# A change to a kernel

A Trainium2 kernel in raw Bass. Each change is traced through the code before it is run; then its result is given, and at the end why.

## The inputs

The reference program's inputs, by name, type and shape:

~~~text
x: float32 [8, 256, 128]
cond_64: float32 [8, 64]
mask_BxS_bf1: bool [8, 256]
L0_cond_g_norm: float32 [128]
L0_cond_Wq: float32 [128, 1024]
L0_cond_Wkv: float32 [128, 128]
L0_cond_q_scale: float32 [64]
L0_cond_k_scale: float32 [64]
L0_cond_null_attn_bias: float32 [16]
L0_cond_w0: float32 [1, 128]
L0_cond_b0: float32 [128]
L0_cond_g0: float32 [128]
L0_cond_w1: float32 [128, 128]
L0_cond_b1: float32 [128]
L0_cond_g1: float32 [128]
L0_cond_w2: float32 [128, 16]
L0_cond_b2: float32 [16]
L0_cond_Wout: float32 [1024, 128]
L0_cond_g_out: float32 [128]
L0_ffn_clip_x: float32 [1]
L0_ffn_clip_down: float32 [1]
L0_ffn_w_gate: float32 [352, 128]
L0_ffn_w_up: float32 [352, 128]
L0_ffn_w_down: float32 [128, 352]
~~~

## The kernel

This version passes the check below. Parts that the changes do not touch are left out, as marked.

~~~python
from contextlib import ExitStack
import concourse.bass as bass
from concourse import mybir
F32 = mybir.dt.float32
F32R = mybir.dt.float32r
BF16 = mybir.dt.bfloat16
I8 = mybir.dt.int8
I32 = mybir.dt.int32
U8 = mybir.dt.uint8
ALU = mybir.AluOpType
ACT = mybir.ActivationFunctionType
AX = mybir.AxisListType
P = 128
B, N, C = 8, 256, 128
H, D = 16, 64
HP = H // 2
I = 352
IT = -(-I // P)
IL = I - (IT - 1) * P
SCALE = 8.0
EPS = 1e-5
QMAX = 127.0
# ... lines 23 to 26 left out
BW = N + 1
# ... lines 28 to 32 left out
    def __init__(self, b, parity, h, kind="loop"):
        self.b, self.parity, self.h, self.kind = b, parity, h, kind
# ... lines 35 to 45 left out
def held(eng, sem, value, passed):
    eng.wait_ge(sem, value)
    eng.sem_inc(passed, 1)
# ... lines 49 to 60 left out
def build(nc, x, cond, mask, g_norm, Wq, Wkv, q_scale, k_scale, null_bias, w0, b0, g0, w1, b1, g1, w2, b2,
          Wout, g_out, clip_x, clip_down, w_gate, w_up, w_down, out):
    table_dram = nc.dram_tensor("relative_table", [H, TABW], F32, kind="Internal")
    with ExitStack() as ctx:
        def sb(name, shape, dt=F32):
            return ctx.enter_context(nc.sbuf_tensor(name, shape, dt))
        def sem(name):
            return ctx.enter_context(nc.semaphore(name))
        ident = sb("ident", [P, P])
        identb = sb("identb", [P, P], BF16)
        neghalf = sb("neghalf", [P, 16])
        X = sb("X", [P, 2 * B, C])
        gcol = sb("gcol", [P, 1])
        wq = sb("wq", [P, H * D])
        wkv = sb("wkv", [P, 2 * D])
        wout = sb("wout", [P, HP, C])
        gout = sb("gout", [P, 1])
# ... lines 78 to 81 left out
        vcol = sb("vcol", [P, 1])
        vnull = sb("vnull", [P, HP, H])
        unull = sb("unull", [H, C])
        nb = sb("nb", [P, H])
        mask_u = sb("mask_u", [1, B * N], U8)
        mrow = sb("mrow", [P, B, KEYS], BF16)
        ones_row = sb("ones_row", [P, P], BF16)
        bias = sb("bias", [P, H, BW])
        w0b, b0b, g0b, b1b, g1b = (sb(n, [P, C]) for n in ("w0b", "b0b", "g0b", "b1b", "g1b"))
        w1s = sb("w1s", [P, C])
        w2s = sb("w2s", [P, H])
        b2c = sb("b2c", [H, 1])
# ... lines 94 to 102 left out
        wrow = sb("wrow", [P, 3, IT, P])
        wmax = sb("wmax", [P, 3, IT])
        wsc = sb("wsc", [P, 3, IT])
        winv = sb("winv", [P, 3, IT])
        wint = sb("wint", [P, 3, IT, P], I8)
        wintb = sb("wintb", [P, 3, IT, P], BF16)
        wT = sb("wT", [P, 3, IT, P], BF16)
        clips = sb("clips", [P, 2])
        sig = sb("sig", [P, 2])
        sdrow = sb("sdrow", [P, C])
# ... lines 113 to 115 left out
        xn = sb("xn", [P, 2, C])
        xT = [sb(f"xT{i}", [P, N]) for i in range(2)]
        xTr = sb("xTr", [P, N])
        kv = sb("kv", [P, 2, 2 * D])
        val = [sb(f"val{i}", [P, 2, D]) for i in range(2)]
        ksq = sb("ksq", [P, 2, D])
        kn2 = sb("kn2", [P, 2])
        rk = sb("rk", [P, 2])
        kz = sb("kz", [P, 2, 2 * P])
# ... lines 125 to 132 stand in the diff
        score = sb("score", [P, 4, KEYS])
        negmax = sb("negmax", [P, 2, H, 2])
        rowsum = sb("rowsum", [P, 2, H, 2])
        rrow = sb("rrow", [P, 2, H, 2])
        prob = sb("prob", [P, 2, H, KEYS])
        pT = sb("pT", [P, 4, 3 * P])
        oT = sb("oT", [P, 2, HP, N])
        pnT = sb("pnT", [H, N])
# ... lines 141 to 156 left out
        hqb = bias[:, :, :].rearrange("p h n -> p (h n)")[:, 0:2 * IT * words].bitcast(BF16)\
# ... lines 158 to 161 left out
        res = spare[:, IT * B * N:(IT + 1) * B * N].rearrange("p (t c) -> p t c", c=C)
        hmax = sb("hmax", [P, IT, 4])
        sds = sb("sds", [P, C])
        bank = [ctx.enter_context(nc.psum_tensor(f"bank{i}", [P, 512], F32)) for i in range(8)]
# ... lines 166 to 175 stand in the diff
        mask_ready = sem("mask_ready")
        mlp_v, mlp_a, mlp_t, mlp_p = sem("mlp_v"), sem("mlp_a"), sem("mlp_t"), sem("mlp_p")
        null_v, null_p, null_t, null_a = sem("null_v"), sem("null_p"), sem("null_t"), sem("null_a")
        w_v, w_p, w_t, w_a, ffn_w = sem("w_v"), sem("w_p"), sem("w_t"), sem("w_a"), sem("ffn_w")
        x_stat, x_aggr, x_eps, x_rstd, x_norm = (sem(n) for n in ("x_stat", "x_aggr", "x_eps", "x_rstd", "x_norm"))
        xT_done, xT_ready, kv_done, kv_ready = (sem(n) for n in ("xT_done", "xT_ready", "kv_done", "kv_ready"))
        k_n2, k_clamp, k_rk, kz_ready, kT_done, kT_hi, kT_lo = (sem(n) for n in (
            "k_n2", "k_clamp", "k_rk", "kz_ready", "kT_done", "kT_hi", "kT_lo"))
        q_done, q_sq, q_n2, q_clamp, q_rq, q_norm, qT_done, qT_hi, qT_lo = (sem(n) for n in (
            "q_done", "q_sq", "q_n2", "q_clamp", "q_rq", "q_norm", "qT_done", "qT_hi", "qT_lo"))
        s_done, scored, exped, inverted, normed = (sem(n) for n in (
            "s_done", "scored", "exped", "inverted", "normed"))
        pT_done, pT_ready, o_done, oT_ready = (sem(n) for n in ("pT_done", "pT_ready", "o_done", "oT_ready"))
        n_done, n_ready, y_done, y_stat, y_aggr, y_eps, y_rstd, y_norm, yT_done, yT_ready, y_max = (sem(n) for n in (
            "n_done", "n_ready", "y_done", "y_stat", "y_aggr", "y_eps", "y_rstd", "y_norm", "yT_done", "yT_ready",
            "y_max"))
        f_v, f_p, f_a, xq_ready, gu_done, gate_ready, h_ready, hmax_ready, hq_ready, down_done, res_ready = (
            sem(n) for n in ("f_v", "f_p", "f_a", "xq_ready", "gu_done", "gate_ready", "h_ready", "hmax_ready",
                             "hq_ready", "down_done", "res_ready"))
        dve_passed, pool_passed = sem("dve_passed"), sem("pool_passed")
        x8, scaled, v_ready = sem("x8"), sem("scaled"), sem("v_ready")
        x_dram = x.rearrange("b (t p) c -> p (b t) c", p=P)
        out_dram = out.rearrange("b (t p) c -> p (b t) c", p=P)
        def row(v):
            return v.partition_broadcast(P)
        def col(v):
            return v.rearrange("(p a) -> p a", a=1)
        block = ctx.enter_context(nc.Block())
        @block.sync
        def _(sp):
            sp.dma_start(X[:, 0:2, :], x_dram[:, 0:2, :]).then_inc(ld_x0, 16)
# ... lines 207 to 226 stand in the diff
            sp.wait_ge(stored, 16 * 4)
        @block.gpsimd
        def _(pool):
            pool.memset(ident[:, :], 0.0).then_inc(consts, 1)
            pool.memset(neghalf[:, :], -0.5).then_inc(consts, 1)
            pool.iota(pos_i[:, :], pattern=[[P, 2]], base=0, channel_multiplier=1).then_inc(iota_done, 1)
            pool.wait_ge(consts, 2)
            pool.affine_select(out=ident[:, :], in_=ident[:, :], compare_op=ALU.not_equal, fill=1.0, base=0,
                               pattern=[[-1, P]], channel_multiplier=1).then_inc(consts, 1)
            pool.memset(kz[:, :, :], 0.0).then_inc(consts, 1)
            pool.memset(table[:, 0:P - 1], NEG).then_inc(consts, 1)
            pool.memset(mrow[:, :, :], 0.0).then_inc(consts, 1)
            pool.memset(ones_row[:, :], 0.0).then_inc(consts, 1)
# ... lines 240 to 254 stand in the diff
                    pool.tensor_scalar(src, src, EPS, 1.0, ALU.add, ALU.mult).then_inc(clamped, 1)
                else:
                    pool.tensor_scalar(src, src, 1e-24, None, ALU.max).then_inc(clamped, 1)
                pool.wait_ge(clamped, n + 1)
                pool.tensor_tensor(dst, src, neghalf[:, 0:width], ALU.pow).then_inc(done, 1)
            def x_power(n):
# ... lines 261 to 268 stand in the diff
                pool.wait_ge(mlp_v, 3 + 4 * layer)
# ... lines 270 to 283 stand in the diff
                    if s.h == 1:
                        x_power(n)
# ... lines 286 to 292 stand in the diff
                    g, par, h = head
                    held(pool, inverted, g + 1, pool_passed)
                    for t, cols in ((1, slice(0, N + 1)), (0, slice(KEYS1, KEYS1 + P + 1))):
                        pool.tensor_scalar(prob[:, par, h, cols], prob[:, par, h, cols], rrow[:, par, h, t:t + 1],
                                           1.0, ALU.mult, ALU.mult).then_inc(normed, 1)
            over_batches(pool, step)
            for k in range(2):
                pool.wait_ge(f_v, 1 + 4 * k)
                pool.partition_all_reduce(gmax[:, k:k + 1], amax[:, k:k + 1], P,
# ... lines 302 to 309 stand in the diff
                act.copy(xT[par][:, :], misc[:, 0:N]).then_inc(xT_ready, 1)
                act.copy(xTr[:, :], misc[:, 0:N][:, ::-1]).then_inc(xT_ready, 1)
            def kv_evac(n):
                act.wait_ge(kv_done, n + 1)
                act.copy(kv[:, :, :], misc[:, N:2 * N].rearrange("p (t c) -> p t c", t=2)).then_inc(kv_ready, 1)
            def v_copy(n, par):
                if not isinstance(n, int) or n > 1:
                    act.wait_ge(o_done, HP * (n - 1))
                act.wait_ge(kv_ready, n + 1)
                act.copy(val[par][:, :, :], kv[:, :, D:2 * D]).then_inc(v_ready, 1)
            def kT_evac_hi(n, par):
                act.wait_ge(kT_done, n + 1)
# ... lines 322 to 331 stand in the diff
                         qT_ps[:, :].rearrange("p (k i) -> p k i", k=4)).then_inc(qT_hi, 1)
            def mlp_silu(layer):
                act.wait_ge(mlp_v, 5 + 4 * layer)
                act.activation(hid[:, :, :], hidn[:, :, :], ACT.Silu).then_inc(mlp_a, 1)
                act.wait_ge(mlp_t, 2 * layer + 1)
# ... lines 337 to 361 stand in the diff
                    for t, cols in ((1, slice(0, N + 1)), (0, slice(KEYS1, KEYS1 + P + 1))):
                        act.wait_ge(scored, 2 * g + (1 if t else 2))
                        act.activation(prob[:, par, h, cols], score[:, h % 4, cols], ACT.Exp, scale=-1.0,
                                       bias=negmax[:, par, h, t:t + 1],
                                       accum_out=rowsum[:, par, h, t:t + 1]).then_inc(exped, 1)
                if head := s.head(L_EVAC):
# ... lines 368 to 372 left out
                    act.copy(pT[:, h % 4, :], trans_ps[h % 2][:, 0:3 * P]).then_inc(pT_ready, 1)
                if s.next:
# ... lines 375 to 377 left out
                    if s.h == 3:
                        kv_evac(n)
                    if s.h == 6:
                        kT_evac_hi(n, par)
# ... lines 382 to 391 stand in the diff
                    act.copy(pnT[:, :], misc[0:H, N:2 * N]).then_inc(n_ready, 1)
            over_batches(act, step)
            for k in range(4):
                for f in range(IT):
# ... lines 396 to 401 left out
                    act.activation(gate[:, n % 2, :], gate_ps[f][:, :], ACT.Silu,
                                   scale=sgu[:, 0, f:f + 1]).then_inc(gate_ready, 1)
            for f in range(IT):
                act.wait_ge(f_v, 8 + f)
                act.copy(hqb[:, f, :], hq[:, f, :]).then_inc(hq_ready, 1)
        @block.tensor
        def _(pe):
# ... lines 409 to 413 left out
            def kv_make(n):
                pe.wait_ge(xT_ready, 2 * (n + 1))
                for t in range(2):
                    last = pe.matmul(misc[:, N + t * P:N + t * P + P], xTr[:, t * P:t * P + P], wkv[:, :],
                                     start=True, stop=True)
                last.then_inc(kv_done, 1)
            def kT_make(n):
                pe.wait_ge(kz_ready, n + 1)
                for a in range(2):
                    for t in range(2):
# ... lines 424 to 435 stand in the diff
                if not isinstance(c, int) or c > 0:
                    pe.wait_ge(qT_lo, c)
                for k in range(4):
                    last = pe.transpose(qT_ps[:, k * P:k * P + P], qn[:, 2 * k:2 * k + 2, :].rearrange("p a d -> p (a d)"),
                                        ident[:, :])
                last.then_inc(qT_done, 1)
            def mlp_turn(layer):
                pe.wait_ge(mlp_a, 2 * layer + 1)
                for t in range(2):
# ... lines 445 to 485 stand in the diff
                    ps = score_ps[s.h % 2]
# ... lines 487 to 493 stand in the diff
                    for t, c0, c1 in ((1, 0, KEYS1), (0, KEYS1, KEYS)):
                        for qq, kk in ((qTh, kTh), (qTh, kTl), (qTl, kTh)):
                            last = pe.matmul(ps[:, c0:c1], qq[s.parity][:, k, t * P:t * P + P],
                                             kk[s.parity][:, a, c0:c1], start=False, stop=qq is qTl,
# ... lines 498 to 507 left out
                if s.h % 2 and (head := s.head(L_VAL)):
# ... lines 509 to 513 left out
                    if not isinstance(pair, int) or pair > 0:
                        pe.wait_ge(oT_ready, pair)
                    for blk, c0, c1, i0 in ((1, 0, N, 0), (0, N, N + P, P)):
                        for a in range(2):
                            last = pe.matmul(val_ps[a * D:a * D + D, i0:N], val[par][:, blk, :],
# ... lines 519 to 524 stand in the diff
                        if not isinstance(n, int):
                            pe.wait_ge(yT_ready, n - 1)
                        xT_make(n)
                    if s.h == 3:
                        kv_make(n)
# ... lines 530 to 536 stand in the diff
                    m, par = s.prev
                    if s.h == 9:
                        if s.next:
                            pe.wait_ge(kT_lo, 2 * (s.b + 2))
                        else:
                            pe.wait_ge(yT_ready, m + 1)
                        for t, at in ((0, KEYS1), (1, 0)):
                            last = pe.transpose(misc[0:H, N + t * P:N + t * P + P], prob[:, par, :, at], ident[:, :])
                        last.then_inc(n_done, 1)
                    if s.h == 10:
                        pe.wait_ge(n_ready, m + 1)
                        pe.wait_ge(oT_ready, HP * (m + 1))
# ... lines 549 to 581 left out
        def _(dve):
            def x_stats(n):
                for t in range(2):
                    dve.bn_stats(stat[:, t, :], X[:, 2 * n + t, :]).then_inc(x_stat, 1)
# ... lines 586 to 588 left out
            def x_normalise(n):
                dve.wait_ge(x_rstd, n + 1)
                dve.wait_ge(x_aggr, 2 * (n + 1))
                for t in range(2):
                    dve.tensor_scalar(xn[:, t, :], X[:, 2 * n + t, :], mv[:, t, 0:1], rstd[:, t:t + 1],
                                      ALU.subtract, ALU.mult).then_inc(x_norm, 1)
            def k_norm2(n):
                dve.wait_ge(kv_ready, n + 1)
                for t in range(2):
                    dve.tensor_tensor_reduce(ksq[:, t, :], kv[:, t, 0:D], kv[:, t, 0:D], 1.0, 0.0,
                                             ALU.mult, ALU.add, kn2[:, t:t + 1]).then_inc(k_n2, 1)
            def k_scale_out(src, t):
                dst = kz[:, t, :].rearrange("p (a r) -> p a r", r=D)[:, 0::3, :]
                return dve.scalar_tensor_tensor(dst, src.unsqueeze(1).broadcast_to([P, 2, D]), rk[:, t:t + 1],
                                                qks[:, :].unsqueeze(1).broadcast_to([P, 2, D]), ALU.mult, ALU.mult)
            def k_normalise(n):
                dve.wait_ge(k_rk, n + 1)
                for t in range(2):
                    last = k_scale_out(kv[:, t, 0:D], t)
                last.then_inc(kz_ready, 1)
            def kT_evac_lo(n, par):
                dve.wait_ge(kT_hi, 2 * (n + 1))
                keysT = misc[:, :].rearrange("p (a k) -> p a k", a=2)
# ... lines 612 to 626 stand in the diff
                dve.tensor_tensor(qTl[par][dst], qT_ps[:, :].rearrange("p (k i) -> p k i", k=4),
                                  qTh[par][dst].bitcast(F32), ALU.subtract).then_inc(qT_lo, 1)
            def mlp_norm(k, g):
                layer = k // 4
                dve.wait_ge(mlp_v, k)
                for t in range(2):
                    last = dve.bn_stats(mst[:, t, :], hid[:, t, :])
                last.then_inc(w_v, 1)
                dve.wait_ge(w_v, layer + 1)
                for t in range(2):
                    last = dve.bn_aggr(mmv[:, t, :], mst[:, t, :])
                last.then_inc(mlp_v, 1)
                dve.wait_ge(mlp_p, 2 * layer + 2)
                for t in range(2):
                    last = dve.tensor_scalar(hidn[:, t, :], hid[:, t, :], mmv[:, t, 0:1], mrs[:, t:t + 1],
                                             ALU.subtract, ALU.mult)
                last.then_inc(mlp_v, 1)
                dve.wait_ge(mlp_v, k + 2)
                dve.tensor_tensor(hidn[:, :, :], hidn[:, :, :], g[:, :].unsqueeze(1).broadcast_to([P, 2, C]),
                                  ALU.mult).then_inc(mlp_v, 1)
# ... lines 647 to 656 stand in the diff
            dve.wait_ge(ld_proj, 16 * 6)
            dve.tensor_scalar(wkv[:, :], wkv[:, :], gcol[:, 0:1], None, ALU.mult).then_inc(proj_ready, 1)
# ... lines 659 to 675 stand in the diff
            for par, at, w in NULLS:
# ... lines 677 to 731 stand in the diff
                        dve.tensor_tensor_reduce(score[:, slot, c0:c0 + w], ps[:, c0:c0 + w], bias[:, s.h, 0:w],
                                                 -1.0, -3.0 * NEG, ALU.add, ALU.min,
                                                 negmax[:, par, s.h, t:t + 1]).then_inc(scored, 1)
                if head := s.head(L_RECIP):
                    g, par, h = head
                    dve.wait_ge(exped, 2 * g + 2)
                    dve.reciprocal(rrow[:, par, h, :], rowsum[:, par, h, :]).then_inc(inverted, 1)
                if s.h % 2 == 0 and (head := s.head(L_OUT)):
                    g, par, h = head
                    pair = s.pair(L_OUT)
                    dve.wait_ge(o_done, pair + 1)
                    dve.tensor_copy(oT[:, par, h // 2, :], val_ps[:, 0:N]).then_inc(oT_ready, 1)
# ... lines 744 to 749 stand in the diff
                    if s.h == 4:
                        k_norm2(n)
                    if s.h == 5:
                        k_normalise(n)
# ... lines 754 to 765 stand in the diff
                        dve.wait_ge(y_done, m + 1)
                        for t in range(2):
                            dve.bn_stats(ost[:, t, :], misc[:, t * P:t * P + P]).then_inc(y_stat, 1)
                        held(dve, y_stat, 2 * (m + 1), dve_passed)
                        for t in range(2):
                            dve.bn_aggr(omv[:, t, :], ost[:, t, :]).then_inc(y_aggr, 1)
                    if s.h == 12:
                        dve.wait_ge(y_rstd, m + 1)
                        for t in range(2):
                            dve.tensor_scalar(yn[:, t, :], misc[:, t * P:t * P + P], omv[:, t, 0:1], ors[:, t:t + 1],
                                              ALU.subtract, ALU.mult).then_inc(y_norm, 1)
                    if s.h == 14:
                        dve.wait_ge(yT_done, m + 1)
                        dve.tensor_scalar(yT[:, bass.ds(m * N, N)], misc[:, 0:N], gout[:, 0:1], None, ALU.mult)\
                           .then_inc(yT_ready, 1)
                        dve.wait_ge(yT_ready, m + 2)
                        dve.tensor_reduce(ymax[:, bass.ds(m, 1)], yT[:, bass.ds(m * N, N)], AX.X, ALU.max,
                                          apply_absolute_value=True).then_inc(y_max, 1)
            over_batches(dve, step)
            def scales(k):
                dve.wait_ge(f_p, k + 1)
                dve.scalar_tensor_tensor(asc[:, k:k + 1], sig[:, k:k + 1], 1.0 / QMAX, gmax[:, k:k + 1], ALU.mult,
                                         ALU.mult).then_inc(f_v, 1)
                dve.wait_ge(f_v, 2 + 4 * k)
                dve.reciprocal(ainv[:, k:k + 1], asc[:, k:k + 1]).then_inc(f_v, 1)
                dve.wait_ge(f_v, 3 + 4 * k)
            def h_absmax(n):
                k, f = n // IT, n % IT
                dve.wait_ge(h_ready, n + 1)
                dve.tensor_reduce(hmax[:, f, k:k + 1], hT[:, f, 512 * k:512 * k + 512], AX.X, ALU.max,
                                  apply_absolute_value=True).then_inc(hmax_ready, 1)
            dve.wait_ge(y_max, B)
            dve.tensor_reduce(amax[:, 0:1], ymax[:, :], AX.X, ALU.max).then_inc(f_v, 1)
            scales(0)
            dve.tensor_scalar(sgu[:, :, :], wsc[:, 0:2, :], asc[:, 0:1], None, ALU.mult).then_inc(f_v, 1)
            for k in range(4):
                cols = slice(512 * k, 512 * k + 512)
                dve.tensor_scalar(xq[:, cols], yT[:, cols], ainv[:, 0:1], None, ALU.mult).then_inc(x8, 1)
# ... lines 804 to 807 left out
            for k in range(4):
                for f in range(IT):
                    n = k * IT + f
                    dve.wait_ge(gate_ready, n + 1)
                    dve.scalar_tensor_tensor(hT[:, f, 512 * k:512 * k + 512], up_ps[f][:, :], sgu[:, 1, f:f + 1],
                                             gate[:, n % 2, :], ALU.mult, ALU.mult).then_inc(h_ready, 1)
# ... lines 814 to 853 left out
~~~

## The check

Each version is built for the chip and then run in the instruction-level simulator with its race detector on. The run must end, and the outputs must be finite and agree with the reference within bounds. A version can fail by a data race, a semaphore race, a deadlock, NaN or inf, wrong values, a read of memory that it has not written, or a refusal by the build. The simulator fills memory that was never written with NaN and refuses most reads of bytes that still belong to an earlier tile.

## Change 1, to the kernel above

~~~diff
--- before.py
+++ after.py
@@ -125,8 +125,8 @@
         kTh = [sb(f"kTh{i}", [P, 2, KEYS], F32R) for i in range(2)]
         kTl = [sb(f"kTl{i}", [P, 2, KEYS], F32R) for i in range(2)]
         sq = sb("sq", [P, 8, D])
-        qn2 = sb("qn2", [P, 8])
-        rq = sb("rq", [P, 8])
+        qn2 = sb("qn2", [P, 4, 8])
+        rq = sb("rq", [P, 4, 8])
         qn = sb("qn", [P, 8, D])
         qTh = [sb(f"qTh{i}", [P, HP, N], F32R) for i in range(2)]
         qTl = [sb(f"qTl{i}", [P, HP, N], F32R) for i in range(2)]
@@ -166,10 +166,11 @@
         score_ps, trans_ps = bank[0:2], bank[2:4]
         val_ps, q_ps, qT_ps, misc = bank[4], bank[5], bank[6], bank[7]
         gate_ps, up_ps, down_ps = bank[0:3], bank[3:6], bank[6:8]
-        w_ps = [bank[i] for i in (0, 1, 4)]
-        ld_x0, ld_x, ld_proj, ld_mlp, ld_misc, ld_ffn = (sem(n) for n in (
-            "ld_x0", "ld_x", "ld_proj", "ld_mlp", "ld_misc", "ld_ffn"))
-        table_out, ld_bias, stored = sem("table_out"), sem("ld_bias"), sem("stored")
+        q_ps0 = [bank[i] for i in (5, 2, 3, 4)]
+        ld_x0, ld_x, ld_proj, ld_mlp0, ld_mlp, ld_rows, ld_misc, ld_wout, ld_ffn = (sem(n) for n in (
+            "ld_x0", "ld_x", "ld_proj", "ld_mlp0", "ld_mlp", "ld_rows", "ld_misc", "ld_wout", "ld_ffn"))
+        table_out, stored = sem("table_out"), sem("stored")
+        ld_bias = [sem(f"ld_bias{k}") for k in range(4)]
         consts = sem("consts")
         iota_done = sem("iota_done")
         proj_ready = sem("proj_ready")
@@ -207,20 +208,24 @@
             for dst, src in ((gcol[:, :], col(g_norm)), (wkv[:, :], Wkv), (wq[:, :], Wq),
                              (condk[:, :], row(cond[0])), (qs[:, :], row(q_scale)), (ks[:, :], row(k_scale))):
                 sp.dma_start(dst, src).then_inc(ld_proj, 16)
-            sp.dma_start(X[:, 2:, :], x_dram[:, 2:, :]).then_inc(ld_x, 16)
-            for dst, src in ((nb[:, :], row(null_bias)),
-                             (mask_u[:, :], mask.rearrange("(a b) n -> a (b n)", a=1)),
-                             (vcol[0:D, :], col(cond[1])), (vcol[D:P, :], col(cond[1])),
-                             (wout[:, :, :], Wout.rearrange("(k p) c -> p k c", p=P)),
-                             (gout[:, :], col(g_out))):
-                sp.dma_start(dst, src).then_inc(ld_misc, 16)
+            for dst, src in ((nb[:, :], row(null_bias)), (mask_u[:, :], mask.rearrange("(a b) n -> a (b n)", a=1))):
+                sp.dma_start(dst, src).then_inc(ld_rows, 16)
             sp.wait_ge(mlp_v, 11)
             sp.wait_ge(consts, 10)
             sp.dma_start(table_dram.ap(), table[:, :]).then_inc(table_out, 16)
             sp.wait_ge(table_out, 16)
             for k in range(4):
                 toeplitz = bass.AP(table_dram, 4 * k * TABW, [[1, P], [TABW, 4], [1, N]])
-                sp.dma_start(bias[:, 4 * k:4 * k + 4, 1:BW], toeplitz).then_inc(ld_bias, 16)
+                sp.dma_start(bias[:, 4 * k:4 * k + 4, 1:BW], toeplitz).then_inc(ld_bias[k], 16)
+            for dst, src in ((wrow[:, 0, 0:IT - 1, :], w_gate[0:(IT - 1) * P, :].rearrange("(t p) c -> p t c", p=P)),
+                             (wrow[:, 1, 0:IT - 1, :], w_up[0:(IT - 1) * P, :].rearrange("(t p) c -> p t c", p=P)),
+                             (wrow[0:IL, 0, IT - 1, :], w_gate[(IT - 1) * P:I, :]),
+                             (wrow[0:IL, 1, IT - 1, :], w_up[(IT - 1) * P:I, :]),
+                             (wrow[:, 2, :, :].rearrange("p t c -> p (t c)")[:, 0:I], w_down),
+                             (clips[:, 0:1], row(clip_x)), (clips[:, 1:2], row(clip_down))):
+                sp.dma_start(dst, src).then_inc(ld_ffn, 16)
+            for dst, src in ((vcol[0:D, :], col(cond[1])), (vcol[D:P, :], col(cond[1])), (gout[:, :], col(g_out))):
+                sp.dma_start(dst, src).then_inc(ld_misc, 16)
             for k in range(4):
                 sp.wait_ge(res_ready, k + 1)
                 sp.dma_start(out_dram[:, 4 * k:4 * k + 4, :], res[:, 4 * k:4 * k + 4, :]).then_inc(stored, 16)
@@ -240,15 +245,6 @@
             pool.memset(vnull[:, :, :], 0.0).then_inc(consts, 1)
             pool.memset(wrow[:, 0:2, IT - 1, :], 0.0).then_inc(consts, 1)
             pool.memset(wrow[:, 2, IT - 1, IL:P], 0.0).then_inc(consts, 1)
-            for dst, src in ((wrow[:, 0, 0:IT - 1, :], w_gate[0:(IT - 1) * P, :].rearrange("(t p) c -> p t c", p=P)),
-                             (wrow[:, 1, 0:IT - 1, :], w_up[0:(IT - 1) * P, :].rearrange("(t p) c -> p t c", p=P))):
-                pool.dma_start(dst, src).then_inc(ld_ffn, 16)
-            pool.wait_ge(consts, 10)
-            for dst, src in ((wrow[0:IL, 0, IT - 1, :], w_gate[(IT - 1) * P:I, :]),
-                             (wrow[0:IL, 1, IT - 1, :], w_up[(IT - 1) * P:I, :]),
-                             (wrow[:, 2, :, :].rearrange("p t c -> p (t c)")[:, 0:I], w_down),
-                             (clips[:, 0:1], row(clip_x)), (clips[:, 1:2], row(clip_down))):
-                pool.dma_start(dst, src).then_inc(ld_ffn, 16)
             def power(src, dst, n, width, before, clamped, done, eps):
                 before()
                 if eps:
@@ -261,8 +257,8 @@
                 power(mv[:, :, 1], rstd[:, :], n, 2, lambda: held(pool, x_aggr, 2 * (n + 1), pool_passed), x_eps, x_rstd, True)
             def k_power(n):
                 power(kn2[:, :], rk[:, :], n, 2, lambda: held(pool, k_n2, 2 * (n + 1), pool_passed), k_clamp, k_rk, False)
-            def q_power(c):
-                power(qn2[:, :], rq[:, :], c, 8, lambda: held(pool, q_n2, c + 1, pool_passed), q_clamp, q_rq, False)
+            def q_power(c, q):
+                power(qn2[:, q, :], rq[:, q, :], c, 8, lambda: held(pool, q_n2, c + 1, pool_passed), q_clamp, q_rq, False)
             def y_power(m):
                 power(omv[:, :, 1], ors[:, :], m, 2, lambda: held(pool, y_aggr, 2 * (m + 1), pool_passed), y_eps, y_rstd, True)
             def mlp_power(layer):
@@ -270,14 +266,16 @@
                 power(mmv[:, :, 1], mrs[:, :], 2 * layer, 2, lambda: None, mlp_p, mlp_p, True)
             mlp_power(0)
             x_power(0)
+            pool.dma_start(X[:, 2:, :], x_dram[:, 2:, :]).then_inc(ld_x, 16)
             pool.wait_ge(null_v, 1)
             power(kn2[:, 0:1], rk[:, 0:1], 0, 1, lambda: None, null_p, null_p, False)
             mlp_power(1)
+            pool.dma_start(wout[:, :, :], Wout.rearrange("(k p) c -> p k c", p=P)).then_inc(ld_wout, 16)
             k_power(0)
-            for c in range(4):
-                q_power(c)
-            pool.wait_ge(ld_misc, 16 * 6)
+            pool.wait_ge(ld_rows, 16 * 2)
             pool.tensor_copy(bias[:, :, 0:1], nb[:, :].unsqueeze(2)).then_inc(w_p, 1)
+            for q in range(4):
+                q_power(q, q)
             def step(s):
                 if s.next:
                     n, _ = s.next
@@ -286,7 +284,7 @@
                     if s.h == 5:
                         k_power(n)
                     if s.h in (3, 6, 9, 12):
-                        q_power(4 * n + s.h // 3 - 1)
+                        q_power(4 * n + s.h // 3 - 1, s.h // 3 - 1)
                 if s.prev and s.h == 11:
                     y_power(s.prev[0])
                 if head := s.head(L_NORM):
@@ -302,8 +300,10 @@
                                           bass.bass_isa.ReduceOp.absmax).then_inc(f_p, 1)
         @block.scalar
         def _(act):
-            for dst, src in ((w0b[:, :], row(w0[0])), (b0b[:, :], row(b0)), (g0b[:, :], row(g0)), (w1s[:, :], w1),
-                             (b1b[:, :], row(b1)), (g1b[:, :], row(g1)), (w2s[:, :], w2), (b2c[:, :], col(b2))):
+            for dst, src in ((w0b[:, :], row(w0[0])), (b0b[:, :], row(b0))):
+                act.dma_start(dst, src).then_inc(ld_mlp0, 16)
+            for dst, src in ((g0b[:, :], row(g0)), (w1s[:, :], w1), (b1b[:, :], row(b1)),
+                             (g1b[:, :], row(g1)), (w2s[:, :], w2), (b2c[:, :], col(b2))):
                 act.dma_start(dst, src).then_inc(ld_mlp, 16)
             def xT_evac(n, par):
                 act.wait_ge(xT_done, n + 1)
@@ -322,10 +322,10 @@
                 keysT = misc[:, :].rearrange("p (a k) -> p a k", a=2)
                 act.copy(kTh[par][:, :, 1:N + 1], keysT).then_inc(kT_hi, 1)
                 act.copy(kTh[par][:, :, KEYS1 + 1:KEYS1 + P + 1], keysT[:, :, P:N]).then_inc(kT_hi, 1)
-            def q_square(c):
+            def q_square(c, ps):
                 act.wait_ge(q_done, c + 1)
                 act.wait_ge(q_n2, c) if not isinstance(c, int) or c > 0 else None
-                act.activation(sq[:, :, :], q_ps[:, :].rearrange("p (h d) -> p h d", d=D), ACT.Square).then_inc(q_sq, 1)
+                act.activation(sq[:, :, :], ps[:, :].rearrange("p (h d) -> p h d", d=D), ACT.Square).then_inc(q_sq, 1)
             def qT_evac_hi(c, q, par):
                 act.wait_ge(qT_done, c + 1)
                 act.copy(qTh[par][:, 4 * (q // 2):4 * (q // 2) + 4, P * (q % 2):P * (q % 2) + P],
@@ -337,25 +337,31 @@
                 act.copy(hidT[:, :], bank[0][:, 0:N]).then_inc(mlp_a, 1)
             mlp_silu(0)
             xT_evac(0, 0)
+            kv_evac(0)
             mlp_silu(1)
-            kv_evac(0)
+            q_square(0, q_ps0[0])
             act.wait_ge(null_t, 1)
             for par, at, w in NULLS:
                 act.copy(kTh[par][:, :, at:at + w],
                          misc[:, 0:2 * P].rearrange("p (a k) -> p a k", a=2)[:, :, 0:w]).then_inc(null_a, 1)
+            q_square(1, q_ps0[1])
             kT_evac_hi(0, 0)
             v_copy(0, 0)
-            for q in range(4):
-                q_square(q)
+            for q in (2, 3):
+                q_square(q, q_ps0[q])
+            for q in range(2):
                 qT_evac_hi(q, q, 0)
-            for k in range(3):
-                act.wait_ge(w_t, k + 1)
-                act.copy(wT[:, k, :, :], w_ps[k][:, 0:IT * P].rearrange("p (t c) -> p t c", t=IT)).then_inc(w_a, 1)
-            act.wait_ge(w_t, 5)
-            act.copy(sdrow[:, :], bank[3][:, 0:C]).then_inc(w_a, 1)
-            act.copy(unull[:, :], bank[2][0:H, 0:C]).then_inc(w_a, 1)
-            act.wait_ge(ld_ffn, 16 * 7)
-            act.activation(sig[:, :], clips[:, :], ACT.Exp, scale=-1.0).then_inc(w_a, 1)
+            def ffn_weights(h):
+                if h in (8, 9, 10):
+                    k = h - 8
+                    act.wait_ge(w_t, k + 1)
+                    act.copy(wT[:, k, :, :], misc[:, 0:IT * P].rearrange("p (t c) -> p t c", t=IT)).then_inc(w_a, 1)
+                if h == 11:
+                    act.wait_ge(w_t, 5)
+                    act.copy(sdrow[:, :], misc[:, 0:C]).then_inc(w_a, 1)
+                    act.copy(unull[:, :], misc[0:H, C:2 * C]).then_inc(w_a, 1)
+                if h == 12:
+                    act.activation(sig[:, :], clips[:, :], ACT.Exp, scale=-1.0).then_inc(w_a, 1)
             def step(s):
                 if head := s.head(L_EXP):
                     g, par, h = head
@@ -382,10 +388,14 @@
                     if s.h == 7:
                         v_copy(n, par)
                     if s.h in (2, 5, 8, 11):
-                        q_square(4 * n + s.h // 3)
+                        q_square(4 * n + s.h // 3, q_ps)
                     if s.h in (5, 8, 11, 14):
                         q = (s.h - 5) // 3
                         qT_evac_hi(4 * n + q, q, par)
+                if s.kind == "first":
+                    if s.h in (1, 4):
+                        qT_evac_hi(2 + s.h // 4, 2 + s.h // 4, 0)
+                    ffn_weights(s.h)
                 if s.prev and s.h == 9:
                     m, _ = s.prev
                     act.wait_ge(n_done, m + 1)
@@ -424,12 +434,12 @@
                         last = pe.transpose(misc[:, a * N + t * P:a * N + t * P + P], kz[:, t, a * P:a * P + P],
                                             ident[:, :])
                 last.then_inc(kT_done, 1)
-            def q_make(n, q, par):
+            def q_make(n, q, par, ps):
                 c = 4 * n + q
-                if not isinstance(c, int) or c > 0:
+                if not isinstance(c, int) or c >= 4:
                     pe.wait_ge(q_norm, c)
                 pe.wait_ge(xT_ready, 2 * n + 1)
-                pe.matmul(q_ps[:, :], xT[par][:, P * (q % 2):P * (q % 2) + P],
+                pe.matmul(ps[:, :], xT[par][:, P * (q % 2):P * (q % 2) + P],
                           wq[:, 512 * (q // 2):512 * (q // 2) + 512], start=True, stop=True).then_inc(q_done, 1)
             def qT_make(c):
                 pe.wait_ge(q_norm, c + 1)
@@ -445,41 +455,54 @@
                     last = pe.transpose(bank[0][:, t * P:t * P + P], hid[:, t, :], ident[:, :])
                 last.then_inc(mlp_t, 1)
                 pe.wait_ge(mlp_a, 2 * layer + 2)
-            pe.wait_ge(consts, 10)
-            pe.wait_ge(ld_mlp, 16 * 8)
+            pe.wait_ge(consts, 3)
+            pe.wait_ge(ld_mlp, 16 * 6)
             mlp_turn(0)
             for t in range(2):
                 last = pe.matmul(bank[1][:, t * P:t * P + P], hidT[:, t * P:t * P + P], w1s[:, :], start=True, stop=True)
             last.then_inc(mlp_t, 1)
             xT_make(0)
+            pe.wait_ge(proj_ready, 2)
+            kv_make(0)
+            q_make(0, 0, 0, q_ps0[0])
             mlp_turn(1)
             pe.matmul(bank[1][0:H, 0:N], w2s[:, :], hidT[:, :], start=True, stop=True).then_inc(mlp_t, 1)
-            pe.wait_ge(proj_ready, 3)
-            kv_make(0)
+            q_make(0, 1, 0, q_ps0[1])
             pe.wait_ge(kv_ready, 1)
             pe.wait_ge(null_v, 2)
             for a in range(2):
                 last = pe.transpose(misc[:, a * P:a * P + P], kz[:, 0, a * P:a * P + P], ident[:, :])
             last.then_inc(null_t, 1)
+            q_make(0, 2, 0, q_ps0[2])
             pe.wait_ge(null_v, 2 + len(NULLS))
             kT_make(0)
-            for q in range(4):
-                q_make(0, q, 0)
+            q_make(0, 3, 0, q_ps0[3])
+            for q in range(2):
                 qT_make(q)
-            for k in range(3):
-                pe.wait_ge(w_v, 5 + k)
-                for t in range(IT):
-                    last = pe.matmul(w_ps[k][:, t * P:t * P + P], wintb[:, k, t, :], identb[:, :], start=True, stop=True)
-                last.then_inc(w_t, 1)
-            pe.wait_ge(w_v, 8)
-            pe.matmul(bank[3][:, 0:C], wrow[:, 2, 0, :], ident[:, :], start=True, stop=True).then_inc(w_t, 1)
-            pe.wait_ge(w_v, 10)
-            pe.wait_ge(ld_misc, 16 * 6)
-            for k in range(HP):
-                last = pe.matmul(bank[2][0:H, 0:C], vnull[:, k, :], wout[:, k, :], start=k == 0, stop=k == HP - 1)
-            last.then_inc(w_t, 1)
             pe.wait_ge(mask_ready, 3)
-            pe.wait_ge(w_a, 5)
+            pe.wait_ge(mlp_v, 11)
+            def ffn_weights(h):
+                if h in (8, 9, 10):
+                    k = h - 8
+                    pe.wait_ge(w_v, 5 + k)
+                    pe.wait_ge(kT_lo, 4)
+                    if k:
+                        pe.wait_ge(w_a, k)
+                    for t in range(IT):
+                        last = pe.matmul(misc[:, t * P:t * P + P], wintb[:, k, t, :], identb[:, :],
+                                         start=True, stop=True)
+                    last.then_inc(w_t, 1)
+                if h == 11:
+                    pe.wait_ge(w_a, 3)
+                    pe.wait_ge(w_v, 10)
+                    pe.matmul(misc[:, 0:C], wrow[:, 2, 0, :], ident[:, :], start=True, stop=True).then_inc(w_t, 1)
+                    pe.wait_ge(ld_wout, 16)
+                    for k in range(HP):
+                        last = pe.matmul(misc[0:H, C:2 * C], vnull[:, k, :], wout[:, k, :], start=k == 0,
+                                         stop=k == HP - 1)
+                    last.then_inc(w_t, 1)
+                if h == 15:
+                    pe.wait_ge(w_a, 5)
             def step(s):
                 if s.live:
                     g = s.b * H + s.h
@@ -487,7 +510,9 @@
                     k, a = s.h // 2, s.h % 2
                     if s.h == 0:
                         pe.wait_ge(kT_lo, 2 * (s.b + 1))
-                        pe.wait_ge(qT_lo, 4 * (s.b + 1))
+                        pe.wait_ge(qT_lo, 2 if s.kind == "first" else 4 * (s.b + 1))
+                    if s.h == HP and s.kind == "first":
+                        pe.wait_ge(qT_lo, 4)
                     if not isinstance(g, int) or g > 1:
                         pe.wait_ge(scored, 2 * g - 2)
                     pe.matmul(ps[:, 0:KEYS], ones_row[:, :], mrow[:, s.b, :], start=True, stop=True)
@@ -519,6 +544,10 @@
                                              pT[:, (h - 1 + a) % 4, c0:c1], start=blk == 1, stop=blk == 0,
                                              skip_group_check=True)
                     last.then_inc(o_done, 1)
+                if s.kind == "first":
+                    if s.h in (1, 3):
+                        qT_make(2 + s.h // 2)
+                    ffn_weights(s.h)
                 if s.next:
                     n, par = s.next
                     if s.h == 2:
@@ -530,7 +559,7 @@
                     if s.h == 6:
                         kT_make(n)
                     if s.h in (2, 5, 8, 11):
-                        q_make(n, s.h // 3, par)
+                        q_make(n, s.h // 3, par, q_ps)
                     if s.h in (5, 8, 11, 14):
                         qT_make(4 * n + (s.h - 5) // 3)
                 if s.prev:
@@ -612,15 +641,15 @@
                 for c0, k0, w in ((1, 0, N), (KEYS1 + 1, P, P)):
                     dve.tensor_tensor(kTl[par][:, :, c0:c0 + w], keysT[:, :, k0:k0 + w],
                                       kTh[par][:, :, c0:c0 + w].bitcast(F32), ALU.subtract).then_inc(kT_lo, 1)
-            def q_norm2(c):
+            def q_norm2(c, q):
                 dve.wait_ge(q_sq, c + 1)
-                dve.tensor_reduce(qn2[:, :], sq[:, :, :], AX.X, ALU.add).then_inc(q_n2, 1)
-            def q_normalise(c):
+                dve.tensor_reduce(qn2[:, q, :], sq[:, :, :], AX.X, ALU.add).then_inc(q_n2, 1)
+            def q_normalise(c, q, ps):
                 dve.wait_ge(q_rq, c + 1)
                 if not isinstance(c, int) or c > 0:
                     dve.wait_ge(qT_done, c)
-                dve.tensor_tensor(qn[:, :, :], q_ps[:, :].rearrange("p (h d) -> p h d", d=D),
-                                  rq[:, :].unsqueeze(2).broadcast_to([P, 8, D]), ALU.mult).then_inc(q_norm, 1)
+                dve.tensor_tensor(qn[:, :, :], ps[:, :].rearrange("p (h d) -> p h d", d=D),
+                                  rq[:, q, :].unsqueeze(2).broadcast_to([P, 8, D]), ALU.mult).then_inc(q_norm, 1)
             def qT_evac_lo(c, q, par):
                 dve.wait_ge(qT_hi, c + 1)
                 dst = (slice(None), slice(4 * (q // 2), 4 * (q // 2) + 4), slice(P * (q % 2), P * (q % 2) + P))
@@ -647,10 +676,11 @@
             dve.wait_ge(iota_done, 1)
             dve.tensor_copy(pos[:, :], pos_i[:, :]).then_inc(mlp_v, 1)
             dve.wait_ge(mlp_v, 1)
-            dve.wait_ge(ld_mlp, 16 * 8)
+            dve.wait_ge(ld_mlp0, 16 * 2)
             for t in range(2):
                 last = dve.scalar_tensor_tensor(hid[:, t, :], w0b[:, :], pos[:, t:t + 1], b0b[:, :], ALU.mult, ALU.add)
             last.then_inc(mlp_v, 1)
+            dve.wait_ge(ld_mlp, 16 * 6)
             mlp_norm(2, g0b)
             dve.wait_ge(ld_x0, 16)
             x_stats(0)
@@ -659,17 +689,19 @@
             dve.tensor_tensor_reduce(ksq[:, 0, :], condk[:, :], condk[:, :], 1.0, 0.0, ALU.mult, ALU.add,
                                      kn2[:, 0:1]).then_inc(null_v, 1)
             x_normalise(0)
+            dve.tensor_scalar(wq[:, :], wq[:, :], gcol[:, 0:1], None, ALU.mult).then_inc(proj_ready, 1)
             dve.wait_ge(mlp_t, 2)
             dve.tensor_tensor(hid[:, :, :], bank[1][:, 0:N].rearrange("p (t c) -> p t c", t=2),
                               b1b[:, :].unsqueeze(1).broadcast_to([P, 2, C]), ALU.add).then_inc(mlp_v, 1)
             mlp_norm(6, g1b)
             dve.scalar_tensor_tensor(qks[:, :], qs[:, :], SCALE, ks[:, :], ALU.mult, ALU.mult).then_inc(proj_ready, 1)
-            dve.tensor_scalar(wq[:, :], wq[:, :], gcol[:, 0:1], None, ALU.mult).then_inc(proj_ready, 1)
             dve.wait_ge(consts, 10)
             dve.tensor_copy(identb[:, :], ident[:, :]).then_inc(mlp_v, 1)
             dve.wait_ge(proj_ready, 3)
             dve.wait_ge(null_p, 2)
             k_scale_out(condk[:, :], 0).then_inc(null_v, 1)
+            k_norm2(0)
+            q_norm2(0, 0)
             dve.wait_ge(mlp_t, 4)
             dve.tensor_scalar(table[:, P - 1:TABW], bank[1][0:H, 0:N], b2c[:, 0:1], None, ALU.add).then_inc(mlp_v, 1)
             dve.wait_ge(null_a, len(NULLS))
@@ -677,55 +709,62 @@
                 dve.tensor_tensor(kTl[par][:, :, at:at + w],
                                   misc[:, 0:2 * P].rearrange("p (a k) -> p a k", a=2)[:, :, 0:w],
                                   kTh[par][:, :, at:at + w].bitcast(F32), ALU.subtract).then_inc(null_v, 1)
-            k_norm2(0)
             k_normalise(0)
+            q_norm2(1, 1)
             kT_evac_lo(0, 0)
-            dve.sem_inc(yT_ready, 1)
-            for q in range(4):
-                q_norm2(q)
-                q_normalise(q)
-                qT_evac_lo(q, q, 0)
-            dve.wait_ge(ld_ffn, 16 * 7)
-            dve.tensor_reduce(wmax[:, 0:2, :], wrow[:, 0:2, :, :], AX.X, ALU.max, apply_absolute_value=True)\
-               .then_inc(w_v, 1)
-            dve.tensor_reduce(wmax[:, 2, 0:1], wrow[:, 2, :, :].rearrange("p t c -> p (t c)"), AX.X, ALU.max,
-                              apply_absolute_value=True).then_inc(w_v, 1)
-            dve.wait_ge(w_v, 4)
-            dve.tensor_copy(wmax[:, 2, 1:IT], wmax[:, 2, 0:1].broadcast_to([P, IT - 1])).then_inc(ffn_w, 1)
-            dve.wait_ge(ffn_w, 1)
-            dve.tensor_scalar(wsc[:, :, :], wmax[:, :, :], 1.0 / QMAX, 1e-30, ALU.mult, ALU.max).then_inc(ffn_w, 1)
-            dve.wait_ge(ffn_w, 2)
-            dve.reciprocal(winv[:, :, :], wsc[:, :, :]).then_inc(ffn_w, 1)
-            dve.wait_ge(ffn_w, 3)
-            for k in range(3):
-                last = dve.tensor_tensor(wint[:, k, :, :], wrow[:, k, :, :],
-                                         winv[:, k, :].unsqueeze(2).broadcast_to([P, IT, P]), ALU.mult)
-            last.then_inc(ffn_w, 1)
-            dve.wait_ge(ffn_w, 4)
-            for k in range(3):
-                dve.tensor_copy(wintb[:, k, :, :], wint[:, k, :, :]).then_inc(w_v, 1)
-            dve.tensor_copy(wrow[:, 2, 0, :], wsc[:, 2, 0:1].broadcast_to([P, P])).then_inc(w_v, 1)
-            dve.wait_ge(ld_misc, 16 * 6)
-            for a in range(2):
-                dst = vnull[a * D:a * D + D, :, :].rearrange("p k h -> p (k h)")[:, a::H + 2]
-                dve.tensor_copy(dst, vcol[a * D:a * D + D, 0:1].broadcast_to([D, HP])).then_inc(w_v, 1)
+            dve.wait_ge(ld_rows, 16 * 2)
             dve.memset(ones_row[0:1, :], 1.0).then_inc(mask_ready, 1)
             mask_v = mask_u[:, :].rearrange("p (b n) -> p b n", b=B)
             dve.tensor_scalar(mrow[0:1, :, 1:N + 1], mask_v[:, :, ::-1], 1.0, -NEG, ALU.subtract,
                               ALU.mult).then_inc(mask_ready, 1)
             dve.tensor_scalar(mrow[0:1, :, KEYS1 + 1:KEYS1 + P + 1], mask_v[:, :, ::-1][:, :, P:N], 1.0, -NEG,
                               ALU.subtract, ALU.mult).then_inc(mask_ready, 1)
-            dve.wait_ge(w_a, 6)
-            dve.tensor_scalar(sig[:, :], sig[:, :], 1.0, None, ALU.add).then_inc(ffn_w, 1)
-            dve.wait_ge(ffn_w, 5)
-            dve.reciprocal(sig[:, :], sig[:, :]).then_inc(ffn_w, 1)
+            dve.sem_inc(yT_ready, 1)
+            q_norm2(2, 2)
+            q_normalise(0, 0, q_ps0[0])
+            q_norm2(3, 3)
+            qT_evac_lo(0, 0, 0)
+            q_normalise(1, 1, q_ps0[1])
+            qT_evac_lo(1, 1, 0)
+            def ffn_weights(h):
+                if h == 3:
+                    dve.wait_ge(ld_ffn, 16 * 7)
+                    dve.tensor_reduce(wmax[:, 0:2, :], wrow[:, 0:2, :, :], AX.X, ALU.max,
+                                      apply_absolute_value=True).then_inc(w_v, 1)
+                if h == 4:
+                    dve.tensor_reduce(wmax[:, 2, 0:1], wrow[:, 2, :, :].rearrange("p t c -> p (t c)"), AX.X, ALU.max,
+                                      apply_absolute_value=True).then_inc(w_v, 1)
+                    dve.wait_ge(w_v, 4)
+                    dve.tensor_copy(wmax[:, 2, 1:IT], wmax[:, 2, 0:1].broadcast_to([P, IT - 1])).then_inc(ffn_w, 1)
+                    dve.wait_ge(ffn_w, 1)
+                    dve.tensor_scalar(wsc[:, :, :], wmax[:, :, :], 1.0 / QMAX, 1e-30, ALU.mult,
+                                      ALU.max).then_inc(ffn_w, 1)
+                    dve.wait_ge(ffn_w, 2)
+                    dve.reciprocal(winv[:, :, :], wsc[:, :, :]).then_inc(ffn_w, 1)
+                if h in (5, 6, 7):
+                    k = h - 5
+                    dve.wait_ge(ffn_w, 3)
+                    dve.tensor_tensor(wint[:, k, :, :], wrow[:, k, :, :],
+                                      winv[:, k, :].unsqueeze(2).broadcast_to([P, IT, P]), ALU.mult).then_inc(ffn_w, 1)
+                    dve.wait_ge(ffn_w, 4 + k)
+                    dve.tensor_copy(wintb[:, k, :, :], wint[:, k, :, :]).then_inc(w_v, 1)
+                if h == 8:
+                    dve.tensor_copy(wrow[:, 2, 0, :], wsc[:, 2, 0:1].broadcast_to([P, P])).then_inc(w_v, 1)
+                    dve.wait_ge(ld_misc, 16 * 3)
+                    for a in range(2):
+                        dst = vnull[a * D:a * D + D, :, :].rearrange("p k h -> p (k h)")[:, a::H + 2]
+                        dve.tensor_copy(dst, vcol[a * D:a * D + D, 0:1].broadcast_to([D, HP])).then_inc(w_v, 1)
+                if h == 15:
+                    dve.wait_ge(w_a, 6)
+                    dve.tensor_scalar(sig[:, :], sig[:, :], 1.0, None, ALU.add).then_inc(ffn_w, 1)
+                    dve.wait_ge(ffn_w, 7)
+                    dve.reciprocal(sig[:, :], sig[:, :]).then_inc(ffn_w, 1)
             dve.wait_ge(w_p, 1)
-            dve.wait_ge(ld_x, 16)
             def step(s):
                 if s.live:
                     g = s.b * H + s.h
                     if s.kind == "first" and s.h % 4 == 0:
-                        dve.wait_ge(ld_bias, 16 * 4)
+                        dve.wait_ge(ld_bias[s.h // 4], 16)
                     held(dve, s_done, g + 1, dve_passed)
                     ps, par, slot = score_ps[s.h % 2], s.parity, s.h % 4
                     for t, c0, w in ((1, 0, N + 1), (0, KEYS1, P + 1)):
@@ -744,6 +783,8 @@
                 if s.next:
                     n, par = s.next
                     if s.h == 0:
+                        if s.kind == "first":
+                            dve.wait_ge(ld_x, 16)
                         x_stats(n)
                     if s.h == 1:
                         x_normalise(n)
@@ -754,12 +795,20 @@
                     if s.h == 7:
                         kT_evac_lo(n, par)
                     if s.h in (3, 6, 9, 12):
-                        q_norm2(4 * n + s.h // 3 - 1)
+                        q_norm2(4 * n + s.h // 3 - 1, s.h // 3 - 1)
                     if s.h in (4, 7, 10, 13):
-                        q_normalise(4 * n + (s.h - 4) // 3)
+                        q = (s.h - 4) // 3
+                        q_normalise(4 * n + q, q, q_ps)
                     if s.h in (6, 9, 12, 15):
                         q = (s.h - 6) // 3
                         qT_evac_lo(4 * n + q, q, par)
+                if s.kind == "first":
+                    if s.h in (0, 1):
+                        q_normalise(2 + s.h, 2 + s.h, q_ps0[2 + s.h])
+                    if s.h in (2, 5):
+                        q = 2 + s.h // 5
+                        qT_evac_lo(q, q, 0)
+                    ffn_weights(s.h)
                 if s.prev:
                     m, _ = s.prev
                     if s.h == 11:
~~~

### Trace

1. The diff in order.
 - `qn2` and `rq` grow to [P, 4, 8].
 - `w_ps` goes and `q_ps0` = banks 5, 2, 3, 4 arrives. New semaphores are `ld_mlp0`, `ld_rows`, `ld_wout` and four `ld_bias`.
 - SP: `nb` and `mask_u` on `ld_rows`; bias slices on own semaphores; the seven FFN loads move here; `vcol` twice and `gout` on `ld_misc`.
 - Pool: FFN loads go; X and `wout` loads arrive; `q_power` takes a slot and runs after the bias copy.
 - ACT: MLP loads split 2 + 6; preamble reordered; FFN copies move into the first batch and read `misc`.
 - PE: waits `consts` 3 first; four `q_make` to four banks; `qT_make` 2 and 3 and FFN matmuls move to the first batch.
 - DVE: the same moves; `ld_x` and `ld_bias[k]` waited inside the steps.

2. Does `pe.wait_ge(consts, 3)` expose a tile? Pool increments run: ident 1, neghalf 2, `affine_select` 3, kz 4, table 5, mrow 6, ones_row 7, vnull 8, wrow 9 and 10. Ident is complete at 3. PE first reads kz after `null_v` 2, and DVE passed `consts` 10 before that increment. The mrow and ones_row reads follow `mask_ready` 3, and vnull follows `w_v` 10, both from DVE after the same wait. Closed.

3. Load counts. `ld_mlp0` gets 2 x 16 and DVE waits 32 before w0b and b0b; `ld_mlp` gets 6 x 16 and both PE and DVE wait 96. `ld_rows` 32 is waited by Pool and DVE. `ld_ffn` has seven loads, waited at 112. `ld_misc` has three, waited at 48 at h == 8, ahead of the later read of gout on DVE. SP passes `consts` 10 before filling wrow, so the memsets precede. `ld_bias[s.h // 4]` at h 0, 4, 8, 12 covers exactly heads 4k to 4k+3. Every wait names the full total of its own semaphore, as the Trainium skill's DMA page requires for landed data.

4. Preamble circularity. DVE gives `proj_ready` 1 (wkv) and 2 (wq) after `x_normalise(0)`, so `kv_make(0)` and `q_make(0, 0)` get both weights; qks gives 3. PE then does `mlp_turn(1)`. ACT does `kv_evac(0)`, `mlp_silu(1)`, `q_square(0)`. DVE reaches `k_norm2(0)` after `null_p` 2, then `q_norm2(0, 0)` on `q_sq` 1, which needs only ACT's silu and PE's `mlp_t` 3. `mlp_t` 4 follows from `mlp_a` 4. No cycle.

5. Can `k_power(0)` overwrite rk while `k_scale_out(condk...)` reads it? The `null_a` chain between them is gone. Pool holds for `k_n2` 2, posted by DVE instructions after the scale-out; the Trainium skill lists VectorE as strict FIFO, and the increments fire on completion. kn2 itself was released by `null_p` 2. Closed. `k_normalise(0)` rewrites kz only after DVE waited `null_a`, itself behind PE's `null_t`.

6. misc before the loop. xT occupies 0:256 and kv 256:512; `kv_make` waits `xT_ready` 2. The null transposes wait `kv_ready` 1. `kT_make(0)` waits `null_v` 2 + len(NULLS), posted after DVE's reads, which follow ACT's. No two engines meet in that bank.

7. Four q chunks. `q_square(c)` waits `q_n2` c, so sq survives until reduced: 0,1,2,3 on ACT alternate with DVE. `q_norm2(3, 3)` needs `q_sq` 4, which needs `q_n2` 3 and `q_done` 4, all before any qT dependence. Pool's `q_power(0..3)` gives `q_rq` 1..4. DVE normalises 0, PE transposes, ACT has finished `q_square(3)` and evacuates hi, DVE lo; then 1 likewise. PE leaves the preamble with `qT_lo` 2 needed at h 0.

8. Chunks 2 and 3 in the first batch.
 - DVE h 0 gives `q_norm` 3; PE h 1 transposes (`qT_lo` 2) giving `qT_done` 3.
 - DVE h 1 waits `qT_done` 3 and gives `q_norm` 4; ACT h 1 gives `qT_hi` 3; DVE h 2 gives `qT_lo` 3.
 - PE h 3 gives `qT_done` 4; ACT h 4 gives `qT_hi` 4; DVE h 5 gives `qT_lo` 4.
 - `q_make(1, 0)` at PE h 2 waits `q_norm` 4, met at DVE h 1. `q_normalise(4)` at DVE h 4 waits `qT_done` 4, from PE h 3. `qT_make(4)` at PE h 5 waits `qT_lo` 4, from DVE h 5.
 - Heads 0 to 7 use k 0..3, filled by chunks 0 and 1; head 8 waits `qT_lo` 4.
 The counts meet without a loop.

9. Do banks 2, 3, 4 collide with `trans_ps` or `val_ps`? Bank 2's last reader is `q_normalise(1)`, and PE passed `q_norm` 2. Bank 3 is read at DVE step 0, bank 4 at step 1. The transpose code's waits and the lags are left out, but head 1's transposed probabilities need DVE's reciprocal for it, queued behind its step-1 scores and so after the bank 3 read. Value products need head 1 normalised too: its reciprocal reads `exped` 4, which cannot precede `scored` of step 1. If that reciprocal sat in step 1 it would precede the bank 4 read, but ACT's exp for head 1 and the odd pair's lag put the value product in a later step; PE also passes `qT_make(3)` with `q_norm` 4 at h 3. Bank 0 and 1 readers are closed by `mlp_a` 4 and `mlp_v` 11.

10. FFN in misc. The h 8 matmul waits `kT_lo` 4, that is both halves of batches 0 and 1, the last misc use in that batch. h 9 and h 10 wait `w_a` 1 and 2, h 11 waits 3; ACT's copies wait `w_t` 1, 2, 3, 5. At h 15 PE waits `w_a` 5 before batch 2's xT writes misc. The unull group's first matmul clears the bank's bits, yet sdrow is a finished single matmul, so its data stay, by the PSUM page of the Trainium skill.

11. DVE counts. `w_v`: 1 and 2 from the MLP, 3, 4 reduces, 5..7 wintb, 8 wrow, 9, 10 vnull. `ffn_w`: 1, 2, 3, then 4..6 wint with waits 4 + k, then sig 7, waited at 7. wrow slot 2 is overwritten at h 8, after wint at h 7. ACT's removed `ld_ffn` wait is covered: `w_t` 5 rests on `w_v` 10, which rests on DVE's `ld_ffn` 112, so clips have landed before the exp.

12. Slot reuse: `q_norm2(4, 0)` rewrites `qn2[:, 0]` after DVE waited `q_rq` 1; Pool rewrites `rq[:, 0]` only after `q_n2` 5, behind `q_normalise(0)` on DVE. X slices 2 onward are read after `ld_x` 16 at h 0; `wout` follows `ld_wout`.

13. Nothing above stays open except exact lags in omitted lines. The riskiest new access is chunk 3 sitting in bank 4 until DVE step 1; PE's `pe.wait_ge(q_norm, c + 1)` in `qT_make(3)` and the softmax chain put value products after it. The forecast is a pass.

Verdict before the run: it passes the check (chance of passing: 84 in 100).

### Result

The version passed the check.

## Why change 1 passed

A near version deadlocked:

~~~text
DeadlockException: Deadlock detected!
simulate(): machine quiescent with 21 timeline(s) still parked — deadlock:
  core 0 I-131: parked on SemWait { wait: SyncWait { sync_type: semaphore, id: 149, ant_name: Some("q_n2"), wait_mode: sem_ge_imm, wait_value: Some(1), wait_reg: None }, receive_overhead_ns: 8 }
  core 0 I-1658: parked on SemWait { wait: SyncWait { sync_type: semaphore, id: 122, ant_name: Some("null_v"), wait_mode: sem_ge_imm, wait_value: Some(8), wait_reg: None }, receive_overhead_ns: 12 }
[cut]
~~~

From that version to this one (the hunks that bear on the fault; 4 others are left out):

~~~diff
--- before.py
+++ after.py
@@ -338,13 +338,15 @@
             mlp_silu(0)
             xT_evac(0, 0)
+            kv_evac(0)
             mlp_silu(1)
-            kv_evac(0)
+            q_square(0, q_ps0[0])
             act.wait_ge(null_t, 1)
             for par, at, w in NULLS:
                 act.copy(kTh[par][:, :, at:at + w],
                          misc[:, 0:2 * P].rearrange("p (a k) -> p a k", a=2)[:, :, 0:w]).then_inc(null_a, 1)
+            q_square(1, q_ps0[1])
             kT_evac_hi(0, 0)
             v_copy(0, 0)
-            for q in range(4):
+            for q in (2, 3):
                 q_square(q, q_ps0[q])
             for q in range(2):
~~~

The code decides this: the preamble streams must not wait on each other in a ring. The riskiest place is DVE's `q_norm2(0, 0)`, which waits `q_sq` 1 ahead of the `kTl` null subtractions.

In the near version ACT ran every `q_square` after `kT_evac_hi(0, 0)`. That copy waits `kT_done` 1. `kT_make(0)` stands behind PE's `pe.wait_ge(null_v, 2 + len(NULLS))`. The message prints a wait for `null_v` to reach 8, so `len(NULLS)` is 6, and DVE posts those six increments only after `q_norm2(0, 0)`. The ring is DVE, `q_sq`, ACT, `kT_done`, PE, `null_v`, DVE.

I-1658 is likely that PE wait. I-131, on `q_n2` 1, is likely Pool's `held` in `q_power(0, 0)`, a victim. The DVE and ACT waits are not among the printed lines.

Here ACT issues `q_square(0, q_ps0[0])` before `act.wait_ge(null_t, 1)`. It needs `q_done` 1, which PE posts before `mlp_turn(1)`, so DVE moves on and `null_v` reaches 8. `q_square(1, q_ps0[1])` stands before `kT_evac_hi(0, 0)` too, but DVE's `q_norm2(1, 1)` would be fed behind that copy as well. The moved `kv_evac(0)` is not needed to open this ring. No separate run isolates one ACT move.

The trace in hindsight. The forecast was right. Step 4 decided it: it places `q_square(0)` after `mlp_silu(1)` on ACT and feeds `q_norm2(0, 0)`. It never follows PE's wait for `null_v` 8 or DVE's increments behind `q_norm2`, so it clears the edge that matters without naming the ring.

Step 4 is incomplete in one detail and false in another. "needs only ACT's silu and PE's `mlp_t` 3" omits `q_done` 1, which `q_square` waits on; PE posts it ahead of `mlp_t` 3, so the conclusion stands. "`proj_ready` 1 (wkv) and 2 (wq) after `x_normalise(0)`" is wrong for wkv, which is scaled before it.

Step 9 rests on left-out lags and transpose lines. The pass settles that doubt for the paths executed in the simulator only; a chip run is not run.

To carry over. When a preamble's work is reordered across engines, follow each early wait on one engine to the instruction that posts it, and check that nothing queued before that instruction waits, directly or through other engines, on something the first engine posts later.
